# A change to a kernel

A Trainium2 kernel in Tile for eight cores. Each change is traced through the code before it is run; then its result is given, and at the end why.

## The reference

~~~python
import numpy as np
import jax
import jax.numpy as jnp
def _softmax(x, axis=-1):
    return jax.nn.softmax(x, axis=axis)
def _gelu(x):
    return jax.nn.gelu(x, approximate=True)
def _silu(x):
    return jax.nn.silu(x)
def _sigmoid(x):
    return jax.nn.sigmoid(x)
def _layernorm(x, axis=-1, eps=1e-05):
    m = jnp.mean(x, axis=axis, keepdims=True)
    v = jnp.var(x, axis=axis, keepdims=True)
    return (x - m) / jnp.sqrt(v + eps)
def _scatter_add(tgt, idx, src, axis=0):
    return tgt.at[idx].add(src)
def _segment_sum(src, seg, n):
    return jax.ops.segment_sum(src, seg, n)
kernel_name = 'mk_xattn_ffn_d1_seqx_r2_4e8f8d'
def setup_float32(seed: int=0):
    np.random.seed(seed)
    _w = jnp.asarray
    def _rec_inputs():
        import jax
        import jax.numpy as jnp
        _rk = jax.random.key(0)
        x = -0.0002928 + 1 * jax.random.normal(jax.random.fold_in(_rk, 1), (2, 2048, 512), jnp.float32)
        _lenS = 2048 - jax.random.randint(jax.random.fold_in(_rk, 7), (2,), 0, max(1, 2048 // 4) + 1, jnp.int32)
        _lenS2 = 77 - jax.random.randint(jax.random.fold_in(_rk, 8), (2,), 0, max(1, 77 // 4) + 1, jnp.int32)
        _ctx_1024P = jax.random.normal(jax.random.fold_in(_rk, 11), (2, 16, 512), jnp.float32)
        _ctx_1024c = jax.random.dirichlet(jax.random.fold_in(_rk, 511), 0.3 * jnp.ones((16,), jnp.float32), (2, 77))
        _ctx_1024t = jnp.einsum('bsk,bkd->bsd', _ctx_1024c, _ctx_1024P)
        _ctx_1024t = _ctx_1024t * jax.lax.rsqrt(jnp.mean(jnp.square(_ctx_1024t)) + 1e-12) * 0.953939
        ctx_1024 = -1.39393e-06 + 0.999914 * (_ctx_1024t + 0.3 * jax.random.normal(jax.random.fold_in(_rk, 611), (2, 77, 512), jnp.float32))
        return (x, ctx_1024)
    x, ctx_1024 = _rec_inputs()
    def _L0_xattn_setup():
        import jax, jax.numpy as jnp
        import numpy as np
        DIM = 512
        NUM_HEADS = 16
        HEAD_DIM = DIM // NUM_HEADS
        key = jax.random.key(0)
        ks = jax.random.split(key, 11)
        B, N, C = (2, 1024, DIM)
        s = 1.0 / np.sqrt(C)
        inp = {'q': jax.random.normal(ks[0], (B, N, C), jnp.float32), 'k': jax.random.normal(ks[1], (B, N, C), jnp.float32), 'v': jax.random.normal(ks[2], (B, N, C), jnp.float32), 'Wq': jax.random.normal(ks[3], (C, C), jnp.float32) * s, 'bq': jnp.zeros((C,), jnp.float32), 'Wk': jax.random.normal(ks[4], (C, C), jnp.float32) * s, 'bk': jnp.zeros((C,), jnp.float32), 'Wv': jax.random.normal(ks[5], (C, C), jnp.float32) * s, 'bv': jnp.zeros((C,), jnp.float32), 'Wo': jax.random.normal(ks[6], (C, C), jnp.float32) * s, 'bo': jnp.zeros((C,), jnp.float32)}
        return inp
    _L0_xattn_all = _L0_xattn_setup()
    _L0_xattn_in = {k: v for k, v in _L0_xattn_all.items() if k in ('Wq', 'bq', 'Wk', 'bk', 'Wv', 'bv', 'Wo', 'bo')}
    del _L0_xattn_all
    def _L0_ffn_setup():
        import jax, jax.numpy as jnp
        import numpy as np
        QMAX = 127.0
        def _ste_round(v):
            return v + jax.lax.stop_gradient(jnp.round(v) - v)
        def _act_fake_quant(x, clip_factor):
            scale = jax.nn.sigmoid(clip_factor) * jnp.max(jnp.abs(x)) / QMAX
            return jnp.clip(_ste_round(x / scale), -QMAX - 1.0, QMAX) * scale
        def _weight_fake_quant(w):
            scale = jnp.max(jnp.abs(w), axis=1, keepdims=True) / QMAX
            return jnp.clip(_ste_round(w / scale), -QMAX - 1.0, QMAX) * scale
        key = jax.random.key(0)
        k1, k2, k3, k4 = jax.random.split(key, 4)
        B, S, H, I = (8, 4096, 512, 1408)
        return {'x': jax.random.normal(k1, (B, S, H), dtype=jnp.float32), 'clip_x': jnp.full((1,), 4.0, dtype=jnp.float32), 'clip_down': jnp.full((1,), 4.0, dtype=jnp.float32), 'w_gate': jax.random.normal(k2, (I, H), dtype=jnp.float32) * 0.02, 'w_up': jax.random.normal(k3, (I, H), dtype=jnp.float32) * 0.02, 'w_down': jax.random.normal(k4, (H, I), dtype=jnp.float32) * 0.02}
    _L0_ffn_all = _L0_ffn_setup()
    _L0_ffn_in = {k: v for k, v in _L0_ffn_all.items() if k in ('clip_x', 'clip_down', 'w_gate', 'w_up', 'w_down')}
    del _L0_ffn_all
    return {'x': x, 'ctx_1024': ctx_1024, 'L0_xattn_Wq': _L0_xattn_in['Wq'], 'L0_xattn_bq': _L0_xattn_in['bq'], 'L0_xattn_Wk': _L0_xattn_in['Wk'], 'L0_xattn_bk': _L0_xattn_in['bk'], 'L0_xattn_Wv': _L0_xattn_in['Wv'], 'L0_xattn_bv': _L0_xattn_in['bv'], 'L0_xattn_Wo': _L0_xattn_in['Wo'], 'L0_xattn_bo': _L0_xattn_in['bo'], 'L0_ffn_clip_x': _L0_ffn_in['clip_x'], 'L0_ffn_clip_down': _L0_ffn_in['clip_down'], 'L0_ffn_w_gate': _L0_ffn_in['w_gate'], 'L0_ffn_w_up': _L0_ffn_in['w_up'], 'L0_ffn_w_down': _L0_ffn_in['w_down']}
def reference_float32(x, ctx_1024, L0_xattn_Wq, L0_xattn_bq, L0_xattn_Wk, L0_xattn_bk, L0_xattn_Wv, L0_xattn_bv, L0_xattn_Wo, L0_xattn_bo, L0_ffn_clip_x, L0_ffn_clip_down, L0_ffn_w_gate, L0_ffn_w_up, L0_ffn_w_down):
    import jax
    import jax.numpy as jnp
    def _L0_xattn_ref(q, k, v, Wq, bq, Wk, bk, Wv, bv, Wo, bo):
        import jax, jax.numpy as jnp
        import numpy as np
        DIM = 512
        NUM_HEADS = 16
        HEAD_DIM = DIM // NUM_HEADS
        B, Nq, C = q.shape
        Nkv = k.shape[1]
        H, D = (NUM_HEADS, HEAD_DIM)
        qh = (q @ Wq.T + bq).reshape(B, Nq, H, D).transpose(0, 2, 1, 3)
        kh = (k @ Wk.T + bk).reshape(B, Nkv, H, D).transpose(0, 2, 1, 3)
        vh = (v @ Wv.T + bv).reshape(B, Nkv, H, D).transpose(0, 2, 1, 3)
        scale = D ** (-0.5)
        attn = jax.nn.softmax(jnp.einsum('bhqd,bhkd->bhqk', qh, kh) * scale, axis=-1)
        out = jnp.einsum('bhqk,bhkd->bhqd', attn, vh)
        out = out.transpose(0, 2, 1, 3).reshape(B, Nq, C)
        return out @ Wo.T + bo
    def _L0_ffn_ref(x, clip_x, clip_down, w_gate, w_up, w_down):
        import jax, jax.numpy as jnp
        import numpy as np
        QMAX = 127.0
        def _ste_round(v):
            return v + jax.lax.stop_gradient(jnp.round(v) - v)
        def _act_fake_quant(x, clip_factor):
            scale = jax.nn.sigmoid(clip_factor) * jnp.max(jnp.abs(x)) / QMAX
            return jnp.clip(_ste_round(x / scale), -QMAX - 1.0, QMAX) * scale
        def _weight_fake_quant(w):
            scale = jnp.max(jnp.abs(w), axis=1, keepdims=True) / QMAX
            return jnp.clip(_ste_round(w / scale), -QMAX - 1.0, QMAX) * scale
        xq = _act_fake_quant(x, clip_x[0])
        gate = jnp.einsum('bsh,ih->bsi', xq, _weight_fake_quant(w_gate))
        up = jnp.einsum('bsh,ih->bsi', xq, _weight_fake_quant(w_up))
        h = _act_fake_quant(jax.nn.silu(gate) * up, clip_down[0])
        return jnp.einsum('bsi,hi->bsh', h, _weight_fake_quant(w_down))
    x = x + _L0_xattn_ref(_layernorm(x, axis=-1), ctx_1024, ctx_1024, L0_xattn_Wq, L0_xattn_bq, L0_xattn_Wk, L0_xattn_bk, L0_xattn_Wv, L0_xattn_bv, L0_xattn_Wo, L0_xattn_bo)
    x = x + _L0_ffn_ref(_layernorm(x, axis=-1), L0_ffn_clip_x, L0_ffn_clip_down, L0_ffn_w_gate, L0_ffn_w_up, L0_ffn_w_down)
    return x
_drawn_inputs = setup_float32
def setup_float32(seed=0):
    import zlib
    import numpy as np
    out = dict(_drawn_inputs(seed))
    spreads = {'L0_xattn_bq': (0.0, 0.32),
     'L0_xattn_bk': (0.0, 0.8),
     'L0_xattn_bv': (0.0, 0.1),
     'L0_xattn_bo': (0.0, 0.1)}
    factors = {}
    for name, (base, spread) in spreads.items():
        noise = np.random.default_rng([zlib.crc32(name.encode()), seed]).standard_normal(out[name].shape)
        drawn = base * np.exp(spread * noise) if base else spread * noise
        out[name] = jnp.asarray(drawn.astype(out[name].dtype))
    for name, factor in factors.items():
        out[name] = (out[name] * factor).astype(out[name].dtype)
    return out
def setup_inputs():
    return {k: jnp.asarray(v).astype(jnp.bfloat16) for k, v in setup_float32(0).items()}
def reference(**inputs):
    out = reference_float32(**{k: v.astype(jnp.float32) for k, v in inputs.items()})
    return jax.tree.map(lambda v: v.astype(jnp.bfloat16), out)
~~~

## The kernel

This version passes the check below. Lines that stand in the diff are not repeated here, as marked.

~~~python
from contextlib import ExitStack
import concourse.bass as bass
from concourse import mybir
from concourse.libnrt import PhysicalAddress, get_dma_mask_from_physical, logical_to_physical_core_id
from concourse.masks import make_identity
F32 = mybir.dt.float32
BF = mybir.dt.bfloat16
I8 = mybir.dt.int8
ALU = mybir.AluOpType
AF = mybir.ActivationFunctionType
X = mybir.AxisListType.X
ALL = ("core_a", "core_b", "hbm")
G8 = [list(range(8))]
NT = 11
NK = 77
def input_shard_spec():
    s = {"x": ("core_a", ("core_b", "hbm"), None), "ctx_1024": ("core_a", None, None)}
    for n in ("L0_xattn_Wq", "L0_xattn_Wk", "L0_xattn_Wv", "L0_xattn_Wo",
              "L0_ffn_w_gate", "L0_ffn_w_up", "L0_ffn_w_down"):
        s[n] = (ALL, None)
    return s
def kernel(tc, ins, outs):
    nc = tc.nc
    out = outs[0]
    with ExitStack() as es:
        sb = es.enter_context(tc.sbuf_pool(name="sb", bufs=1))
        wk = es.enter_context(tc.sbuf_pool(name="wk", bufs=2))
        es.enter_context(tc.manual_schedule(engines={mybir.EngineType.PE, mybir.EngineType.Activation,
                                                     mybir.EngineType.DVE, mybir.EngineType.Pool}))
# ... lines 30 to 36 stand in the diff
        def PA(shape, dt=F32):
            return ps.tile(shape, dt, name="pa", tag="a", bufs=4)
        def PS2(shape, dt=F32):
            return ps.tile(shape, dt, name="pb", tag="s", bufs=2)
        wA = S("wA", [128, 2, 512], BF)
        xt = S("xt", [128, 4, 512], BF)
        ctx = S("ctx", [NK, 512], BF)
        bqk = S("bqk", [8, 128], BF)
        bvb = S("bvb", [NK, 512], BF)
        bob = S("bob", [128, 512], BF)
        clip = S("clip", [128, 2], BF)
        wgu = S("wgu", [96, 4, 512], BF)
        wdn = S("wdn", [64, 1408], BF)
        xin = ins["x"].rearrange("b (t p) c -> p (b t) c", p=128)
        wg, wu = ins["L0_ffn_w_gate"], ins["L0_ffn_w_up"]
        nc.sync.dma_start(out=wA[0:64, 0], in_=ins["L0_xattn_Wk"][:, :])
# ... lines 53 to 73 stand in the diff
        make_identity(nc, idf[:])
        mh = S("mh", [128, 1])
# ... lines 76 to 87 stand in the diff
        WT = S("WT", [128, 2, 8, 512], BF)
        WKQ = WT[:, 0].rearrange("p r (j c k) -> p k c (r j)", c=4, k=2)
        WVO = WT[:, 1].rearrange("p r (c k j) -> p k c r j", c=4, k=2)
        payG = S("payG", [128, 16, 4, 2, NT], BF)
        payD = S("payD", [128, NT, 64], BF)
        wallG = S("wallG", [128, 8, 1408], BF)
        wallD = S("wallD", [128, 8, NT * 64], BF)
        WGU = wallG[:].rearrange("p r (q c k t) -> p k c t (r q)", q=16, c=4, k=2)
# ... lines 96 to 106 stand in the diff
        xb = S("xb", [128, 4, 512])
        scl = S("scl", [128, 8])
        winv = S("winv", [128, 8])
        mv, rs, xn = {}, {}, {}
        def ln_stats(t, src, dd):
            st = wk.tile([128, 6], F32, name="st")
            mv[t] = sb.tile([128, 3], F32, name=f"mv{dd}{t}")
            rs[t] = sb.tile([128, 2], F32, name=f"rs{dd}{t}")
            nc.vector.bn_stats(out=st[:], in_=src)
            nc.vector.bn_aggr(out=mv[t][:, 0:2], in_=st[:])
            nc.vector.tensor_scalar(out=mv[t][:, 2:3], in0=mv[t][:, 1:2], scalar1=1e-5, scalar2=None, op0=ALU.add)
        def ln_pow(t):
            nc.gpsimd.tensor_tensor(out=rs[t][:, 0:1], in0=mv[t][:, 2:3], in1=mh[:], op=ALU.pow)
        def ln1_norm(t):
            xn[t] = wk.tile([128, 512], BF, name="xn", bufs=4)
            nc.vector.tensor_scalar(out=xn[t][:], in0=xt[:, t], scalar1=mv[t][:, 0:1], scalar2=rs[t][:, 0:1],
                                    op0=ALU.subtract, op1=ALU.mult)
        def ln1_tr(t):
            p = PA([128, 4, 128], BF)
            for c in range(4):
                nc.tensor.transpose(p[:, c], xn[t][:, c * 128:(c + 1) * 128], idb[:])
            nc.scalar.copy(out=xnT[:, :, t * 128:(t + 1) * 128], in_=p[:])
        def watt(s):
            p = PA([128, 4, 128], BF)
            for c in range(4):
                nc.tensor.transpose(p[:, c], wA[:, s, c * 128:(c + 1) * 128], idb[:])
            if s == 0:
                nc.scalar.copy(out=payA[:, 0].rearrange("p (j c k) -> p c k j", c=4, k=2),
                               in_=p[:].rearrange("p c (k j) -> p c k j", k=2))
            else:
                nc.scalar.copy(out=payA[:, 1], in_=p[:].rearrange("p c f -> p (c f)"))
        def amax_w(s):
            n = 96 if s % 2 == 0 else 80
            nc.vector.tensor_reduce(out=amx[0:n, s:s + 1], in_=wgu[0:n, s], axis=X, op=ALU.max,
                                    apply_absolute_value=True)
        def inv_w(a, b):
            nc.vector.tensor_scalar(out=scl[:, a:b], in0=amx[:, a:b], scalar1=1.0 / 127.0, scalar2=None, op0=ALU.mult)
            nc.vector.reciprocal(out=winv[:, a:b], in_=scl[:, a:b])
        w8, wq = {}, {}
        def quant_w(s):
            n = 96 if s % 2 == 0 else 80
            w8[s] = wk.tile([96, 512], I8, name="w8")
            wq[s] = wk.tile([96, 512], BF, name="wq")
            nc.scalar.activation(out=w8[s][0:n], in_=wgu[0:n, s], func=AF.Copy, scale=winv[0:n, s:s + 1])
            nc.gpsimd.tensor_copy(out=wq[s][0:n], in_=w8[s][0:n])
        def tr_w(s):
            n = 96 if s % 2 == 0 else 80
            T0, nT = (0, 6) if s % 2 == 0 else (6, 5)
# ... lines 155 to 244 stand in the diff
            nc.vector.tensor_copy(out=nmaxT[:, t * 128:(t + 1) * 128], in_=p[:])
        eT = {}
        def scores(hf, dp):
# ... lines 248 to 373 stand in the diff
            m = S(name + "m", [128, 1])
            nc.vector.reduce_max(out=m[:], in_=col, axis=X)
            p = PA([128, 128])
            nc.tensor.matmul(p[:], lhsT=m[:].to_broadcast([128, 128]), rhs=idf[:], start=True, stop=True)
            m2 = S(name + "m2", [128, 1])
            nc.vector.reduce_max(out=m2[:], in_=p[:], axis=X)
            inc = cc.remote_dma_broadcast_einops(al[:], m2[:], remote_sem=cc.sems[5 + which],
                                                 repeat="R p f -> S p (R f)")
            cc.wait_inc(cc.sems[5 + which], inc, acquire=[al[:]])
            sc = S(name + "sc", [128, 1])
            iv = S(name + "iv", [128, 1])
            nc.vector.reduce_max(out=sc[:], in_=al[:], axis=X)
            nc.vector.tensor_scalar(out=sc[:], in0=sc[:], scalar1=kc[:, which:which + 1], scalar2=None, op0=ALU.mult)
            nc.vector.reciprocal(out=iv[:], in_=sc[:])
            return sc, iv
        sx, ix = global_scale(am2[:], 0, xal, "gx")
        xq = S("xq", [128, 4, 512], BF)
        x8 = [wk.tile([128, 512], I8, name="x8", bufs=4) for c in range(4)]
        for c in (1, 3):
            nc.scalar.activation(out=x8[c][:], in_=xT[c // 2][:, c % 2], func=AF.Copy, scale=ix[:])
        nc.vector.tensor_scalar(out=x8[0][:], in0=xT[0][:, 0], scalar1=ix[:], scalar2=None, op0=ALU.mult)
        nc.vector.tensor_copy(out=xq[:, 0], in_=x8[0][:])
        nc.vector.tensor_copy(out=xq[:, 1], in_=x8[1][:])
# ... lines 397 to 410 stand in the diff
            for k, pp in ((0, pg), (1, pu)):
                for c in range(4):
                    nc.tensor.matmul(pp[:], lhsT=WGU[:, k, c, T], rhs=xq[:, c], start=(c == 0), stop=(c == 3))
            sg = wk.tile([128, 512], F32, name="sg")
            nc.scalar.activation(out=sg[:], in_=pg[:], func=AF.Silu, scale=gsc[:, T, 0:1])
            nc.vector.scalar_tensor_tensor(out=hT[:, :, T], in0=pu[:].rearrange("p (t r) -> p t r", t=4),
                                           scalar=gsc[:, T, 1:2], in1=sg[:].rearrange("p (t r) -> p t r", t=4),
# ... lines 418 to 430 stand in the diff
        big = lt.tile([128, 8, 4, 512], BF, name="big")
        hq, h8 = {}, {}
        def quant_h(t):
            h8[t] = wk.tile([128, NT, 128], I8, name="h8")
            hq[t] = wk.tile([128, NT, 128], BF, name="hq")
            nc.vector.tensor_scalar(out=h8[t][:, 0:4], in0=hT[:, t, 0:4], scalar1=ih[:], scalar2=None, op0=ALU.mult)
            for a, b in ((4, 8), (8, 11)):
                nc.scalar.activation(out=h8[t][:, a:b], in_=hT[:, t, a:b], func=AF.Copy, scale=ih[:])
            for a, b in ((0, 4), (4, 8), (8, 11)):
                nc.vector.tensor_copy(out=hq[t][:, a:b], in_=h8[t][:, a:b])
        def down(t):
            for hf in range(2):
                cols = slice(hf * 256, hf * 256 + 256)
                p = PA([128, 256])
                for T in range(NT):
                    nc.tensor.matmul(p[:], lhsT=hq[t][:, T], rhs=WDN[:, T, 4 * hf:4 * hf + 4],
                                     start=(T == 0), stop=(T == NT - 1))
                yt = wk.tile([128, 256], F32, name="yt")
                nc.vector.tensor_tensor(out=yt[:], in0=p[:], in1=swh[:, cols], op=ALU.mult)
                nc.vector.tensor_tensor(out=y[:, t, cols], in0=yt[:], in1=x1[:, t, cols], op=ALU.add)
        quant_h(0)
        nc.vector.tensor_scalar(out=swh[:], in0=swd[:], scalar1=sh[:], scalar2=None, op0=ALU.mult)
        quant_h(1)
        down(0)
        quant_h(2)
        down(1)
        quant_h(3)
        down(2)
        down(3)
        ov = out.rearrange("b (r t p) (h c) -> t h p (b r) c", t=4, p=128, h=2)
        bv = big[:].rearrange("p r t (h c) -> p r t h c", h=2)
        yv = y[:].rearrange("p t (h c) -> p t h c", h=2)
        with tc.collective(replica_groups=G8, shared_outs=[big[:]], sems=8) as c2:
            for arm in tc.SwitchCoreId([mybir.EngineType.Pool, mybir.EngineType.SP], n=256):
                base = arm.logical - arm.logical % 8
                rank = arm.logical % 8
                def phys(r):
                    return PhysicalAddress.from_phys(
                        logical_to_physical_core_id((base % 128) + r, (arm.logical // 128) % 4, trn_type="TRN2"))
                tgt = phys(0)
                mask = get_dma_mask_from_physical(arm.pa.phys, tgt.phys)
                for i in range(8):
                    c2.remote_dma(bv[:, rank, i // 2, i % 2], yv[:, i // 2, i % 2], remote_sem=c2.sems[i],
                                  pid=tgt.pnc, routing_id=tgt.rid, dma_engine_mask=mask)
                if rank == 0:
                    tot = sum(bin(get_dma_mask_from_physical(phys(r).phys, tgt.phys)).count("1") for r in range(8))
                    for i in range(8):
                        c2.wait_inc(c2.sems[i], tot, acquire=[bv[:, :, i // 2, i % 2]])
                    for i in range(8):
                        nc.sync.dma_start(out=ov[i // 2, i % 2], in_=bv[:, :, i // 2, i % 2])
~~~

## The check

Each version is built for the chip and then run in the instruction-level simulator with its race detector on. The run must end, and the outputs must be finite and agree with the reference within bounds. A version can fail by a data race, a semaphore race, a deadlock, NaN or inf, wrong values, a read of memory that it has not written, or a refusal by the build. The simulator fills memory that was never written with NaN and refuses most reads of bytes that still belong to an earlier tile. Tile gives a tile its slot at its first write; tiles of one tag take their slots in the order in which the code first writes them, while other ready work may be reordered; a deadlock over slots is found when the kernel is built.

## Change 1, to the kernel above

~~~diff
--- before.py
+++ after.py
@@ -30,7 +30,7 @@
         ps = es.enter_context(tc.psum_pool(name="ps", bufs=4))
         ea = ExitStack()
         at = ea.enter_context(tc.sbuf_pool(name="at", bufs=1))
-        attn = {"wA", "ctx", "payA", "WT", "xnT", "QT", "kbd", "V", "nmax", "nmaxT", "oT", "ctxT", "bvb", "bob", "xt",
+        attn = {"wA", "ctx", "payA", "WT", "xnT", "QT", "kT", "Vx", "nmax", "nmaxT", "ctxT", "bvb", "bob", "xt",
                 "sel"}
         def S(name, shape, dt=F32):
             return (at if name in attn else sb).tile(shape, dt, name=name)
@@ -53,21 +53,22 @@
         nc.scalar.dma_start(out=wA[64:128, 0], in_=ins["L0_xattn_Wq"][:, :])
         nc.sync.dma_start(out=xt[:, 0], in_=xin[:, 0])
         nc.scalar.dma_start(out=xt[:, 1], in_=xin[:, 1])
+        nc.scalar.preload_act_table(AF.Exp)
         nc.sync.dma_start(out=wA[0:64, 1], in_=ins["L0_xattn_Wv"][:, :])
-        nc.scalar.dma_start(out=wA[64:128, 1], in_=ins["L0_xattn_Wo"][:, :])
+        nc.sync.dma_start(out=wA[64:128, 1], in_=ins["L0_xattn_Wo"][:, :])
         nc.sync.dma_start(out=xt[:, 2:4], in_=xin[:, 2:4])
+        nc.sync.dma_start(out=ctx[:], in_=ins["ctx_1024"][0, :, :])
+        nc.sync.dma_start(out=bqk[0:4], in_=ins["L0_xattn_bq"].rearrange("(t p) -> t p", p=128))
+        nc.sync.dma_start(out=bqk[4:8], in_=ins["L0_xattn_bk"].rearrange("(t p) -> t p", p=128))
         nc.sync.dma_start(out=wgu[:, 0], in_=wg[0:96, :])
         nc.sync.dma_start(out=wgu[0:80, 1], in_=wg[96:176, :])
         nc.sync.dma_start(out=wgu[:, 2], in_=wu[0:96, :])
         nc.sync.dma_start(out=wgu[0:80, 3], in_=wu[96:176, :])
-        nc.sync.dma_start(out=wdn[:], in_=ins["L0_ffn_w_down"][:, :])
-        nc.sync.dma_start(out=ctx[:], in_=ins["ctx_1024"][0, :, :])
-        nc.sync.dma_start(out=bqk[0:4], in_=ins["L0_xattn_bq"].rearrange("(t p) -> t p", p=128))
-        nc.sync.dma_start(out=bqk[4:8], in_=ins["L0_xattn_bk"].rearrange("(t p) -> t p", p=128))
         nc.sync.dma_start(out=bvb[:], in_=ins["L0_xattn_bv"][:].partition_broadcast(NK))
         nc.sync.dma_start(out=bob[:], in_=ins["L0_xattn_bo"][:].partition_broadcast(128))
         nc.sync.dma_start(out=clip[:, 0:1], in_=ins["L0_ffn_clip_x"][:].partition_broadcast(128))
         nc.sync.dma_start(out=clip[:, 1:2], in_=ins["L0_ffn_clip_down"][:].partition_broadcast(128))
+        nc.sync.dma_start(out=wdn[:], in_=ins["L0_ffn_w_down"][:, :])
         idf = S("idf", [128, 128])
         idb = S("idb", [128, 128], BF)
         make_identity(nc, idb[:])
@@ -76,12 +77,14 @@
         nc.vector.memset(mh[:], -0.5)
         amx = S("amx", [128, 8])
         nc.vector.memset(amx[:], 1.0)
-        kbd = S("kbd", [128, 4, 4 * NK], BF)
-        nc.vector.memset(kbd[:], 0.0)
         nmax = S("nmax", [128, 4, 4, 32], BF)
         nc.vector.memset(nmax[:], 0.0)
-        onesb = S("onesb", [NK, 32], BF)
-        nc.vector.memset(onesb[:], 1.0)
+        onesf = S("onesf", [1, 128])
+        nc.vector.memset(onesf[:], 1.0)
+        Vx = S("Vx", [NK, 16, 33], BF)
+        nc.vector.memset(Vx[:], 1.0)
+        warm = S("warm", [128, 512], BF)
+        nc.vector.memset(warm[:], 0.0)
         selr = S("selr", [128, 4])
         sel = S("sel", [128, 4, NK], BF)
         payA = S("payA", [128, 2, 512], BF)
@@ -96,11 +99,13 @@
         WDN = wallD[:].rearrange("p r (t c) -> p t r c", t=NT)
         sct = S("sct", [8, 16, 8])
         sca = S("sca", [8, 8, 128])
+        sdt = S("sdt", [1, 64])
+        sda = S("sda", [1, 8, 64])
         xal = S("xal", [128, 8])
         hal = S("hal", [128, 8])
         cx = ExitStack()
         cc = cx.enter_context(tc.collective(
-            replica_groups=G8, shared_outs=[WT[:, 0], WT[:, 1], sca[:], wallG[:], wallD[:], xal[:], hal[:]], sems=7))
+            replica_groups=G8, shared_outs=[WT[:, 0], WT[:, 1], sca[:], wallG[:], wallD[:], xal[:], hal[:], sda[:]], sems=8))
         def bcast(i, dst, src):
             return cc.remote_dma_broadcast_einops(dst, src, remote_sem=cc.sems[i], repeat="R p f -> S p R f")
         xnT = S("xnT", [128, 4, 512], BF)
@@ -155,90 +160,58 @@
             p = PA([128, 4, 96], BF)
             for c in range(4):
                 nc.tensor.transpose(p[:, c, 0:n], wq[s][0:n, c * 128:(c + 1) * 128], idb[0:n, 0:n])
-            nc.vector.tensor_copy(out=payG[:, :, :, s // 2, T0:T0 + nT].rearrange("p q c t -> p c t q"),
-                                  in_=p[:, :, 0:n].rearrange("p c (t q) -> p c t q", q=16))
-        watt(0)
-        ln_stats(0, xt[:, 0], "a")
-        ln_pow(0)
-        i0 = bcast(0, WT[:, 0], payA[:, 0])
-        watt(1)
-        ln_stats(1, xt[:, 1], "a")
-        ln_pow(1)
-        i1 = bcast(1, WT[:, 1], payA[:, 1])
-        ln1_norm(0)
-        ln1_tr(0)
-        ln_stats(2, xt[:, 2], "a")
-        ln_pow(2)
-        ln1_norm(1)
-        ln1_tr(1)
-        ln_stats(3, xt[:, 3], "a")
-        ln_pow(3)
-        ln1_norm(2)
-        ln1_tr(2)
-        amax_w(0)
-        ln1_norm(3)
-        ln1_tr(3)
-        amax_w(1)
-        inv_w(0, 2)
-        quant_w(0)
-        quant_w(1)
-        amax_w(2)
-        amax_w(3)
-        inv_w(2, 4)
-        quant_w(2)
-        tr_w(0)
-        quant_w(3)
-        tr_w(1)
-        nc.vector.tensor_reduce(out=amx[0:64, 4:5], in_=wdn[:], axis=X, op=ALU.max, apply_absolute_value=True)
-        inv_w(4, 8)
-        wd8 = S("wd8", [64, 1408], I8)
-        wdq = S("wdq", [64, NT, 128], BF)
-        nc.scalar.activation(out=wd8[:], in_=wdn[:], func=AF.Copy, scale=winv[0:64, 4:5])
-        tr_w(2)
-        tr_w(3)
-        nc.gpsimd.tensor_copy(out=wdq[:].rearrange("p t (r q) -> p r t q", r=8),
-                              in_=wd8[:].rearrange("p (r t q) -> p r t q", r=8, t=NT))
-        cc.wait_inc(cc.sems[0], i0, acquire=[WT[:, 0]])
-        cc.wait_inc(cc.sems[1], i1, acquire=[WT[:, 1]])
+            nc.scalar.copy(out=payG[:, :, :, s // 2, T0:T0 + nT].rearrange("p q c t -> p c t q"),
+                           in_=p[:, :, 0:n].rearrange("p c (t q) -> p c t q", q=16))
+        def warm_pe(n):
+            p = PS2([128, 2, 512])
+            for i in range(n):
+                nc.tensor.matmul(p[:, 0], lhsT=idb[:], rhs=warm[:], start=True, stop=True)
         bcol = S("bcol", [128, 8])
-        p = PA([128, 8], BF)
-        nc.tensor.transpose(p[:], bqk[:], idb[0:8, 0:8])
-        nc.vector.tensor_copy(out=bcol[:], in_=p[:])
         ctxT = S("ctxT", [128, 4, NK], BF)
-        p = PA([128, 4, NK + 1], BF)
-        for c in range(4):
-            nc.tensor.transpose(p[:, c, 0:NK], ctx[:, c * 128:(c + 1) * 128], idb[0:NK, 0:NK])
-        nc.vector.tensor_copy(out=ctxT[:], in_=p[:, :, 0:NK])
-        nc.vector.reduce_sum(out=selr[:], in_=idf[:].rearrange("p (g j) -> p j g", j=32)[:, 0:4, :], axis=X)
-        nc.vector.tensor_copy(out=sel[:], in_=selr[:].unsqueeze(2).to_broadcast([128, 4, NK]))
-        p = PA([128, 4, NK])
-        for d in range(4):
-            for c in range(4):
-                nc.tensor.matmul(p[:, d], lhsT=WKQ[:, 0, c, d * 128:(d + 1) * 128], rhs=ctxT[:, c],
-                                 start=(c == 0), stop=(c == 3))
-        for g in range(4):
-            r = slice(32 * g, 32 * g + 32)
-            nc.vector.tensor_tensor(out=kbd[r, :, g * NK:(g + 1) * NK], in0=p[r],
-                                    in1=bcol[r, 4:8].unsqueeze(2).to_broadcast([32, 4, NK]), op=ALU.add)
+        kT = S("kT", [128, 4, NK], BF)
         QT = S("QT", [128, 4, 512], BF)
-        for d in range(4):
-            p = PA([128, 512])
-            for c in range(4):
-                nc.tensor.matmul(p[:], lhsT=WKQ[:, 1, c, d * 128:(d + 1) * 128], rhs=xnT[:, c],
-                                 start=(c == 0), stop=(c == 3))
-            nc.scalar.activation(out=QT[:, d], in_=p[:], func=AF.Identity, bias=bcol[:, d:d + 1], scale=1.0)
         ec = S("ec", [128, 2])
         kc = S("kc", [128, 2])
-        nc.scalar.activation(out=ec[:], in_=clip[:], func=AF.Exp, scale=-1.0)
         nmaxT = S("nmaxT", [128, 512], BF)
-        oT = S("oT", [128, 4, 512], BF)
-        V = S("V", [NK, 512], BF)
+        def bias_cols():
+            p = PA([128, 8], BF)
+            nc.tensor.transpose(p[:], bqk[:], idb[0:8, 0:8])
+            nc.vector.tensor_copy(out=bcol[:], in_=p[:])
+        def ctx_tr():
+            p = PA([128, 4, NK + 1], BF)
+            for c in range(4):
+                nc.tensor.transpose(p[:, c, 0:NK], ctx[:, c * 128:(c + 1) * 128], idb[0:NK, 0:NK])
+            nc.vector.tensor_copy(out=ctxT[:], in_=p[:, :, 0:NK])
+        def k_proj():
+            p = PA([128, 4, NK])
+            for d in range(4):
+                for c in range(4):
+                    nc.tensor.matmul(p[:, d], lhsT=WKQ[:, 0, c, d * 128:(d + 1) * 128], rhs=ctxT[:, c],
+                                     start=(c == 0), stop=(c == 3))
+            nc.vector.tensor_tensor(out=kT[:], in0=p[:], in1=bcol[:, 4:8].unsqueeze(2).to_broadcast([128, 4, NK]),
+                                    op=ALU.add)
+        def v_proj():
+            p = PA([NK, 512])
+            for c in range(4):
+                nc.tensor.matmul(p[:], lhsT=ctxT[:, c], rhs=WVO[:, 0, c], start=(c == 0), stop=(c == 3))
+            nc.vector.tensor_tensor(out=Vx[:, :, 0:32], in0=p[:].rearrange("k (h d) -> k h d", d=32),
+                                    in1=bvb[:].rearrange("k (h d) -> k h d", d=32), op=ALU.add)
+        def q_proj(hf):
+            rows = slice(hf * 256, hf * 256 + 256)
+            for d in range(4):
+                p = PA([128, 256])
+                for c in range(4):
+                    nc.tensor.matmul(p[:], lhsT=WKQ[:, 1, c, d * 128:(d + 1) * 128], rhs=xnT[:, c, rows],
+                                     start=(c == 0), stop=(c == 3))
+                nc.scalar.activation(out=QT[:, d, rows], in_=p[:], func=AF.Identity, bias=bcol[:, d:d + 1], scale=1.0)
         def row_max(t):
-            for d in range(4):
+            for g in range(4):
+                r = slice(32 * g, 32 * g + 32)
                 p = PA([128, 4, NK])
-                nc.tensor.matmul(p[:].rearrange("p g k -> p (g k)"), lhsT=QT[:, d, t * 128:(t + 1) * 128],
-                                 rhs=kbd[:, d], start=True, stop=True)
-                nc.vector.tensor_reduce(out=nmax[:, t, :, d], in_=p[:], axis=X, op=ALU.max, negate=True)
+                for d in range(4):
+                    nc.tensor.matmul(p[:, d], lhsT=QT[r, d, t * 128:(t + 1) * 128], rhs=kT[r, d],
+                                     start=True, stop=True)
+                nc.vector.tensor_reduce(out=nmax[:, t, g, 0:4], in_=p[:], axis=X, op=ALU.max, negate=True)
         def max_tr(t):
             p = PA([128, 128], BF)
             nc.tensor.transpose(p[:], nmax[:, t].rearrange("p g j -> p (g j)"), idb[:])
@@ -248,126 +221,176 @@
             rows = slice(hf * 256, hf * 256 + 256)
             sp = [PS2([NK, 2, 2, 256]) for _ in range(2)]
             eT[hf, dp] = [wk.tile([NK, 2, 2, 256], BF, name=f"eT{i}") for i in range(2)]
-            for dd in range(2):
-                d = 2 * dp + dd
-                for g in range(4):
-                    r = slice(32 * g, 32 * g + 32)
-                    nc.tensor.matmul(sp[g // 2][:, g % 2, dd], lhsT=kbd[r, d, g * NK:(g + 1) * NK],
-                                     rhs=QT[r, d, rows], start=True, stop=False)
-                for g in range(4):
-                    r = slice(32 * g, 32 * g + 32)
-                    nc.tensor.matmul(sp[g // 2][:, g % 2, dd], lhsT=sel[r, d], rhs=nmaxT[r, rows],
-                                     start=False, stop=True)
             for i in range(2):
+                for dd in range(2):
+                    d = 2 * dp + dd
+                    for g in (2 * i, 2 * i + 1):
+                        r = slice(32 * g, 32 * g + 32)
+                        nc.tensor.matmul(sp[i][:, g % 2, dd], lhsT=kT[r, d], rhs=QT[r, d, rows],
+                                         start=True, stop=False)
+                    for g in (2 * i, 2 * i + 1):
+                        r = slice(32 * g, 32 * g + 32)
+                        nc.tensor.matmul(sp[i][:, g % 2, dd], lhsT=sel[r, d], rhs=nmaxT[r, rows],
+                                         start=False, stop=True)
                 nc.scalar.activation(out=eT[hf, dp][i][:], in_=sp[i][:], func=AF.Exp, scale=float(32 ** -0.5))
-        def attend(hf, dp):
-            rows = slice(hf * 256, hf * 256 + 256)
-            av = PA([128, 2, 256])
-            sm = PA([128, 2, 256])
-            for dd in range(2):
-                d = 2 * dp + dd
-                for g in range(4):
-                    r = slice(32 * g, 32 * g + 32)
-                    e = eT[hf, dp][g // 2]
-                    nc.tensor.matmul(sm[r, dd], lhsT=onesb[:], rhs=e[:, g % 2, dd],
-                                     start=True, stop=True, tile_position=(0, 32 * g))
-            for dd in range(2):
-                d = 2 * dp + dd
-                for g in range(4):
-                    r = slice(32 * g, 32 * g + 32)
-                    e = eT[hf, dp][g // 2]
-                    h = 4 * d + g
-                    nc.tensor.matmul(av[r, dd], lhsT=V[:, h * 32:h * 32 + 32], rhs=e[:, g % 2, dd],
-                                     start=True, stop=True, tile_position=(0, 32 * g))
-            rec = wk.tile([128, 2, 256], F32, name="rec")
-            nc.vector.reciprocal(out=rec[:], in_=sm[:])
-            nc.vector.tensor_tensor(out=oT[:, 2 * dp:2 * dp + 2, rows], in0=av[:], in1=rec[:], op=ALU.mult)
+        o = {}
+        def attend(t, dp):
+            p = PA([128, 8, 33])
+            if dp == 0:
+                o[t] = wk.tile([128, 16, 32], BF, name="o")
+            for hh in range(8):
+                dd, g = hh // 4, hh % 4
+                e = eT[t // 2, dp][g // 2]
+                nc.tensor.matmul(p[:, hh], lhsT=e[:, g % 2, dd, (t % 2) * 128:(t % 2) * 128 + 128],
+                                 rhs=Vx[:, 8 * dp + hh], start=True, stop=True)
+            rec = wk.tile([128, 8], F32, name="rec")
+            nc.vector.reciprocal(out=rec[:], in_=p[:, :, 32])
+            nc.vector.tensor_tensor(out=o[t][:, 8 * dp:8 * dp + 8], in0=p[:, :, 0:32],
+                                    in1=rec[:].unsqueeze(2).to_broadcast([128, 8, 32]), op=ALU.mult)
+        oT = {}
+        def o_tr(t):
+            p = PA([128, 4, 128], BF)
+            of = o[t][:].rearrange("p h d -> p (h d)")
+            for c in range(4):
+                nc.tensor.transpose(p[:, c], of[:, c * 128:(c + 1) * 128], idb[:])
+            oT[t] = wk.tile([128, 4, 128], BF, name="oT")
+            nc.scalar.copy(out=oT[t][:], in_=p[:])
         x1 = S("x1", [128, 4, 512])
         am2 = S("am2", [128, 4])
         xn2 = {}
+        junk = S("junk", [128, 512], BF)
         def wo(t):
             p = PA([128, 512])
             for d in range(4):
-                nc.tensor.matmul(p[:], lhsT=oT[:, d, t * 128:(t + 1) * 128], rhs=WVO[:, 1, d],
-                                 start=(d == 0), stop=(d == 3))
-            nc.vector.tensor_tensor(out=x1[:, t], in0=p[:], in1=xb[:, t], op=ALU.add)
-            ln_stats(t, x1[:, t], "b")
-            ln_pow(t)
-        def ln2(t, on_act):
+                nc.tensor.matmul(p[:], lhsT=oT[t][:, d], rhs=WVO[:, 1, d], start=(d == 0), stop=(d == 3))
+            m = S(f"m{t}", [128, 6])
+            mv[t] = m
+            nc.vector.scalar_tensor_tensor(out=x1[:, t], in0=p[:], scalar=1.0, in1=xb[:, t],
+                                           op0=ALU.mult, op1=ALU.add, accum_out=m[:, 0:1])
+            nc.scalar.activation(out=junk[:], in_=x1[:, t], func=AF.Square, accum_out=m[:, 1:2])
+        def ln2(t):
+            m = mv[t]
+            nc.vector.tensor_scalar(out=m[:, 2:3], in0=m[:, 0:1], scalar1=1.0 / 512.0, scalar2=None, op0=ALU.mult)
+            nc.vector.tensor_tensor(out=m[:, 5:6], in0=m[:, 2:3], in1=m[:, 2:3], op=ALU.mult)
+            nc.vector.tensor_scalar(out=m[:, 5:6], in0=m[:, 5:6], scalar1=-1.0, scalar2=1e-5, op0=ALU.mult,
+                                    op1=ALU.add)
+            nc.vector.scalar_tensor_tensor(out=m[:, 3:4], in0=m[:, 1:2], scalar=1.0 / 512.0, in1=m[:, 5:6],
+                                           op0=ALU.mult, op1=ALU.add)
+            nc.gpsimd.tensor_tensor(out=m[:, 4:5], in0=m[:, 3:4], in1=mh[:], op=ALU.pow)
             xn2[t] = wk.tile([128, 512], F32, name="xn2", bufs=4)
-            if on_act:
-                nc.vector.scalar_tensor_tensor(out=rs[t][:, 1:2], in0=mv[t][:, 0:1], scalar=-1.0, in1=rs[t][:, 0:1],
-                                               op0=ALU.mult, op1=ALU.mult)
-                nc.scalar.activation(out=xn2[t][:], in_=x1[:, t], func=AF.Identity, scale=rs[t][:, 0:1],
-                                     bias=rs[t][:, 1:2])
-            else:
-                nc.vector.tensor_scalar(out=xn2[t][:], in0=x1[:, t], scalar1=mv[t][:, 0:1], scalar2=rs[t][:, 0:1],
-                                        op0=ALU.subtract, op1=ALU.mult)
+            nc.vector.scalar_tensor_tensor(out=m[:, 5:6], in0=m[:, 2:3], scalar=-1.0, in1=m[:, 4:5],
+                                           op0=ALU.mult, op1=ALU.mult)
+            nc.scalar.activation(out=xn2[t][:], in_=x1[:, t], func=AF.Identity, scale=m[:, 4:5], bias=m[:, 5:6])
         def ln2_max(t):
             nc.vector.tensor_reduce(out=am2[:, t:t + 1], in_=xn2[t][:], axis=X, op=ALU.max,
                                     apply_absolute_value=True)
+        watt(0)
+        ln_stats(0, xt[:, 0], "a")
+        ln_pow(0)
+        i0 = bcast(0, WT[:, 0], payA[:, 0])
+        watt(1)
+        ln_stats(1, xt[:, 1], "a")
+        ln_pow(1)
+        ln1_norm(0)
+        ln1_tr(0)
+        ln_stats(2, xt[:, 2], "a")
+        ln_pow(2)
+        i1 = bcast(1, WT[:, 1], payA[:, 1])
+        ln1_norm(1)
+        ln1_tr(1)
+        bias_cols()
+        ctx_tr()
+        warm_pe(7)
+        ln_stats(3, xt[:, 3], "a")
+        ln_pow(3)
+        ln1_norm(2)
+        cc.wait_inc(cc.sems[0], i0, acquire=[WT[:, 0]])
+        cc.wait_inc(cc.sems[1], i1, acquire=[WT[:, 1]])
+        nc.vector.reduce_sum(out=selr[:], in_=idf[:].rearrange("p (g j) -> p j g", j=32)[:, 0:4, :], axis=X)
+        k_proj()
+        q_proj(0)
+        ln1_norm(3)
+        ln1_tr(2)
+        ln1_tr(3)
+        nc.vector.tensor_copy(out=sel[:], in_=selr[:].unsqueeze(2).to_broadcast([128, 4, NK]))
+        amax_w(0)
+        amax_w(1)
+        inv_w(0, 2)
         row_max(0)
-        p = PA([NK, 512])
-        for c in range(4):
-            nc.tensor.matmul(p[:], lhsT=ctxT[:, c], rhs=WVO[:, 0, c], start=(c == 0), stop=(c == 3))
-        nc.vector.tensor_tensor(out=V[:], in0=p[:], in1=bvb[:], op=ALU.add)
+        q_proj(1)
+        quant_w(0)
+        quant_w(1)
+        amax_w(2)
         row_max(1)
         max_tr(0)
         max_tr(1)
-        p = PA([128, NT, 64], BF)
-        for T in range(NT):
-            nc.tensor.transpose(p[:, T], wdq[:, T], idb[0:64, 0:64])
-        nc.vector.tensor_copy(out=payD[:], in_=p[:])
+        scores(0, 0)
+        amax_w(3)
+        inv_w(2, 4)
+        quant_w(2)
+        quant_w(3)
+        tr_w(0)
+        tr_w(1)
+        row_max(2)
+        v_proj()
+        scores(0, 1)
+        tr_w(2)
+        tr_w(3)
         p = PA([8, 128])
         nc.tensor.transpose(p[:], scl[:], idf[:])
         nc.vector.tensor_copy(out=sct[:].rearrange("s q t -> s t q"), in_=p[:].rearrange("s (t q) -> s t q", q=16))
         i2 = bcast(2, sca[:], sct[:].rearrange("s q t -> s (q t)"))
         i3 = bcast(3, wallG[:], payG[:].rearrange("p q c k t -> p (q c k t)"))
-        i4 = bcast(4, wallD[:], payD[:].rearrange("p t c -> p (t c)"))
         for t in range(4):
             nc.gpsimd.tensor_tensor(out=xb[:, t], in0=xt[:, t], in1=bob[:], op=ALU.add)
-        scores(0, 0)
-        row_max(2)
-        scores(0, 1)
-        attend(0, 0)
         row_max(3)
         max_tr(2)
         max_tr(3)
+        attend(0, 0)
+        attend(1, 0)
         scores(1, 0)
         attend(0, 1)
+        o_tr(0)
+        attend(1, 1)
+        o_tr(1)
         scores(1, 1)
         wo(0)
         wo(1)
-        ln2(0, False)
+        attend(2, 0)
+        attend(3, 0)
+        ln2(0)
+        ln2(1)
+        nc.scalar.activation(out=ec[:], in_=clip[:], func=AF.Exp, scale=-1.0)
+        nc.vector.tensor_scalar(out=ec[:], in0=ec[:], scalar1=1.0, scalar2=None, op0=ALU.add)
+        nc.vector.reciprocal(out=ec[:], in_=ec[:])
+        nc.vector.tensor_scalar(out=kc[:], in0=ec[:], scalar1=1.0 / 127.0, scalar2=None, op0=ALU.mult)
+        attend(2, 1)
+        o_tr(2)
+        attend(3, 1)
+        o_tr(3)
         ln2_max(0)
-        ln2(1, False)
         ln2_max(1)
-        attend(1, 0)
+        xT = [PS2([128, 2, 512]) for _ in range(2)]
+        def tr2(t):
+            for c in range(4):
+                nc.tensor.transpose(xT[c // 2][:, c % 2, t * 128:(t + 1) * 128], xn2[t][:, c * 128:(c + 1) * 128],
+                                    idf[:])
+        wo(2)
+        wo(3)
+        tr2(0)
+        tr2(1)
         cc.wait_inc(cc.sems[2], i2, acquire=[sca[:]])
         scol = S("scol", [128, NT, 2])
         p = PA([128, NT, 2])
         for T in range(NT):
-            s, o = (0, T) if T < 6 else (1, T - 6)
-            nc.tensor.matmul(p[:, T], lhsT=sca[:].rearrange("s r (q t) -> s t (r q)", t=8)[:, o],
+            s, k = (0, T) if T < 6 else (1, T - 6)
+            nc.tensor.matmul(p[:, T], lhsT=sca[:].rearrange("s r (q t) -> s t (r q)", t=8)[:, k],
                              rhs=idf[0:8, s:s + 3:2], start=True, stop=True)
-        nc.vector.tensor_copy(out=scol[:], in_=p[:])
-        nc.vector.tensor_scalar(out=ec[:], in0=ec[:], scalar1=1.0, scalar2=None, op0=ALU.add)
-        nc.vector.reciprocal(out=ec[:], in_=ec[:])
-        nc.vector.tensor_scalar(out=kc[:], in0=ec[:], scalar1=1.0 / 127.0, scalar2=None, op0=ALU.mult)
-        attend(1, 1)
-        xT = [PS2([128, 2, 512]) for _ in range(2)]
-        def tr2(t):
-            for c in range(4):
-                nc.tensor.transpose(xT[c // 2][:, c % 2, t * 128:(t + 1) * 128], xn2[t][:, c * 128:(c + 1) * 128],
-                                    idf[:])
-        tr2(0)
-        tr2(1)
-        wo(2)
-        wo(3)
-        ln2(2, True)
-        ln2(3, True)
+        ln2(2)
+        ln2(3)
         ln2_max(2)
         ln2_max(3)
+        nc.scalar.copy(out=scol[:], in_=p[:])
         tr2(2)
         tr2(3)
         def global_scale(col, which, al, name):
@@ -397,14 +420,18 @@
         nc.vector.tensor_scalar(out=x8[2][:], in0=xT[1][:, 0], scalar1=ix[:], scalar2=None, op0=ALU.mult)
         nc.vector.tensor_copy(out=xq[:, 2], in_=x8[2][:])
         nc.vector.tensor_copy(out=xq[:, 3], in_=x8[3][:])
+        nc.scalar.preload_act_table(AF.Silu)
         gsc = S("gsc", [128, NT, 2])
         nc.vector.tensor_scalar(out=gsc[:], in0=scol[:], scalar1=sx[:], scalar2=None, op0=ALU.mult)
         cc.wait_inc(cc.sems[3], i3, acquire=[wallG[:]])
-        cc.wait_inc(cc.sems[4], i4, acquire=[wallD[:]])
         ea.close()
         lt = es.enter_context(tc.sbuf_pool(name="lt", bufs=1, reuse_waits="tile"))
         hT = lt.tile([128, 4, NT, 128], F32, name="hT")
         am3 = S("am3", [128, NT])
+        wd8 = S("wd8", [64, 1408], I8)
+        wdq = S("wdq", [64, NT, 128], BF)
+        swd = S("swd", [128, 512])
+        inc = {}
         for T in range(NT):
             pg = PA([128, 512])
             pu = PA([128, 512])
@@ -418,13 +445,32 @@
                                            op0=ALU.mult, op1=ALU.mult)
             nc.vector.tensor_reduce(out=am3[:, T:T + 1], in_=hT[:, :, T], axis=mybir.AxisListType.XY, op=ALU.max,
                                     apply_absolute_value=True)
+            if T < 2:
+                nc.vector.tensor_reduce(out=amx[0:64, 4 + T:5 + T], in_=wdn[:, T * 704:T * 704 + 704], axis=X,
+                                        op=ALU.max, apply_absolute_value=True)
             if T == 1:
-                swd = S("swd", [128, 512])
+                nc.vector.tensor_tensor(out=amx[0:64, 4:5], in0=amx[0:64, 4:5], in1=amx[0:64, 5:6], op=ALU.max)
+                inv_w(4, 5)
+                nc.scalar.activation(out=wd8[:], in_=wdn[:], func=AF.Copy, scale=winv[0:64, 4:5])
+                nc.gpsimd.tensor_copy(out=wdq[:].rearrange("p t (r q) -> p r t q", r=8),
+                                      in_=wd8[:].rearrange("p (r t q) -> p r t q", r=8, t=NT))
+            if T == 4:
+                p = PS2([128, NT, 64], BF)
+                for k in range(NT):
+                    nc.tensor.transpose(p[:, k], wdq[:, k], idb[0:64, 0:64])
+                nc.scalar.copy(out=payD[:], in_=p[:])
+                p = PS2([1, 64])
+                nc.tensor.transpose(p[:], scl[0:64, 4:5], idf[0:64, 0:64])
+                nc.scalar.copy(out=sdt[:], in_=p[:])
+                inc[7] = bcast(7, sda[:], sdt[:])
+                inc[4] = bcast(4, wallD[:], payD[:].rearrange("p t c -> p (t c)"))
+            if T == 8:
+                cc.wait_inc(cc.sems[7], inc[7], acquire=[sda[:]])
                 p = PS2([128, 512])
-                nc.tensor.matmul(p[:], lhsT=idf[0:8, 4:5].to_broadcast([8, 128]),
-                                 rhs=sca[:].rearrange("s r (q t) -> s r t q", t=8)[:, :, 0:4], start=True, stop=True)
+                nc.tensor.matmul(p[:], lhsT=onesf[:], rhs=sda[:].rearrange("o r c -> o (r c)"), start=True, stop=True)
                 nc.scalar.copy(out=swd[:], in_=p[:])
         sh, ih = global_scale(am3[:], 1, hal, "gh")
+        cc.wait_inc(cc.sems[4], inc[4], acquire=[wallD[:]])
         cx.close()
         swh = S("swh", [128, 512])
         y = S("y", [128, 4, 512], BF)
~~~

### Trace

1. Hunk by hunk.
   - Pool set: `kbd`, `V`, `oT` leave `attn`; `kT`, `Vx` enter.
   - Loads: DMAs reordered, `wdn` last, Exp table preload.
   - Constants: `kbd` and `onesb` memsets go; `onesf`, `Vx`, `warm` memsets come.
   - Collective: `sdt`, `sda` added, `sems=8`.
   - Setup body: `tr_w` evacuates on ACT; projections become functions; early `wdn` quantisation and `inv_w(4, 8)` removed.
   - `row_max` uses `kT` per row group; `scores` goes per `i`; `attend` is per 128 rows with a 33rd ones column; new `o`, `oT` in `wk`; `wo`/`ln2` use sums.
   - New main order; `scol` evacuated on ACT later.
   - FFN loop: `wdn` handled at T=0, 1, 4, 8 with sems 7 and 4; `cc.wait_inc(cc.sems[4]...)` moves to before `cx.close()`.

2. Do the constants cover new reads? `Vx` is memset to 1.0 over [77,16,33], and `v_proj` overwrites `0:32`, so column 32 stays 1. `warm` and `onesf` are memset whole. `warm_pe` writes only a PS2 tile that nobody reads. Each is closed by its own memset.

3. `row_max(t)`: for g=0 a PA tile [128,4,77] fp32 is 1232 bytes, one bank. Its four matmuls all use partitions 0-31; g=3 uses 96-127 in a different tile. Do different row tiles meet in one bank? No: `p = PA([128, 4, NK])` stands inside the g loop. `nmax[:, t, g, 0:4]` puts max for d at row 32g+d after the transpose, which matches `sel[r, d]`.

4. `scores`: sp[i] is [77,2,2,256] fp32, 4096 bytes, two banks, and `g % 2` picks the bank. For i=0, g=0 goes to bank 0 and g=1 to bank 1. Each bank receives one row group only, first kT then sel with `start=False`. The dd=1 start clears bank bits when dd=0 is already complete. Values stay right.

5. `attend(0,0)`: p is [128,8,33] fp32, 1056 bytes. Head index 8*dp+hh equals 4*d+g with d=2*dp+dd. The e slice for t=1 is columns 128-255. For t=3 it is eT[1,dp], the same columns. The reciprocal reads column 32, the softmax sum. Matches.

6. Slots. eT: [0,0] and [0,1] fill two; [1,0] needs attend(0,0) and attend(1,0), both earlier in the order; [1,1] needs attend(0,1) and attend(1,1), also earlier. `o[2]` follows o_tr(0), `o[3]` follows o_tr(1). `oT[2]` follows wo(0), `oT[3]` follows wo(1). The `scol` PSUM tile stays live across ln2(2), ln2(3), but no PA tile is created before `nc.scalar.copy(out=scol[:], in_=p[:])`. The xT pair comes after scores(1,1)'s exps. No slot cycle is seen.

7. `ln2`: m0 sum, m1 sum of squares; m2 = mean; m5 = 1e-5 - mean²; m3 = m1/512 + m5 = var + eps; m4 = power -0.5; m5 = -mean*rstd. Every column is written before its read. The arithmetic is correct.

8. Removed `inv_w(4, 8)`: who writes `scl[:, 4:8]` now? `scl = S("scl", [128, 8])` has no memset in any printed line; `amx` is memset to 1.0. The writers before the broadcast are `inv_w(0, 2)`, which writes `scl[:, 0:2]`, and `inv_w(2, 4)`, which writes `scl[:, 2:4]`. `inv_w(4, 5)` comes only in the FFN loop at T == 1, and columns 5-7 are never written.

9. Who reads them? After tr_w(3): `nc.tensor.transpose(p[:], scl[:], idf[:])` reads all eight columns on 128 partitions, into `p = PA([8, 128])`. Program order on PE and DVE puts this before the FFN loop, so columns 4-7 are bytes never written under this tile, 4 x 4 bytes per partition. In the earlier version `inv_w(4, 8)` filled all four columns from `amx`. The read is on every core and every schedule.

10. Do the bad columns stay harmless? Output row s of the transpose comes from column s, so rows 4-7 are NaN. The copy to `sct` takes all 8 rows and `bcast(2, ...)` spreads them to `sca`. The scol matmul contracts over all 8 partitions: lhsT is `sca[...][:, k]`, rhs `idf[0:8, s:s+3:2]`, which holds zeros at rows 4-7. NaN times 0 is NaN, so every `scol` value, then `gsc`, `sg` and `hT`, would be NaN. The stray columns are therefore not hidden downstream either.

11. Remaining places. At T == 4, `scl[0:64, 4:5]` is written at T == 1 by `inv_w(4, 5)`. `sda` flattens to [1,512] in r*64+c order, equal to the old (r, t, q) order, and K=1 with `onesf` [1,128] broadcasts it. The PSUM tile copied to `payD` is 1408 bytes in one bank. `wallD` is first read in `down`, after the moved wait on sems[4]. Whether the broadcast helper takes one partition is not printed; the Trainium skill does not say. Space: sb and wk together grow by roughly 5 KiB, while the sb, wk and lt tiles total near 185 KiB against the roughly 208 KiB that the Trainium skill's SBUF page calls usable, so there is room.

12. Weighing. The one certain fault is the PE transpose of `scl[:]` with columns 4-7 never written. It is met before the attention output and does not depend on timing. NaN in `scol` and the output is its consequence, so the first failure should be the read of unwritten memory, with NaN as the other face of the same fault. The forecast is a failure at that transpose.

Verdict before the run: it reads memory that it has not written, or goes out of bounds (chance of passing: 3 in 100).

### Result

The version produced NaN or inf.

~~~text
concourse.bass_interp.WorkerFailure: Worker process crashed during simulation: 1 (exit code 1), 2 (exit code 1), 3 (exit code 1), 4 (exit code 1), 6 (exit code 1), 7 (exit code 1), 8 (exit code 1)
Worker 1 raised bass_rust.NonfiniteError: pa_527 has 512 nan elements, 50%
(The other workers' errors are in this exception's `raised`, and on stderr.)
~~~

## Trying a fix

Steps 8 to 10 found this fault. `pa_527` fits `p = PA([8, 128])`: 1024 elements, of which rows 4-7 hold 4 x 128 = 512, the 50% reported. `scl[:, 4:8]` needs finite values before that transpose; `amx` already holds ones for them.

~~~diff
--- before.py
+++ after.py
@@ -327,5 +327,5 @@
         scores(0, 0)
         amax_w(3)
-        inv_w(2, 4)
+        inv_w(2, 8)
         quant_w(2)
         quant_w(3)
~~~

`inv_w(2, 8)` fills columns 2-7 from `amx`, whose columns 4-7 are still 1.0, so rows 4-7 become 1/127 and meet zeros of `idf` in the `scol` matmul. The later `inv_w(4, 5)` replaces column 4 after the transpose has read it. No tile or instruction is added. The remaining risk is in what the stop hid: the one-partition `sda` broadcast and the new FFN steps, which trace correctly. Chance of passing: 84 in 100.

The patched version passed the check.

The pass confirms that giving columns 4 to 7 a value before the transpose removes the failure, in the simulator; the patched version was not run on a chip. The patch cures the fault: it restores a missing write. It adds no instruction and gives up nothing of the change, since `inv_w(4, 5)` still sets the real `wdn` scale at `T == 1`. Column 4 until then, and columns 5 to 7 throughout, are filler.

## Why change 1 failed

The deciding rule is the check's NaN fill of memory that was never written. Before the change, `inv_w(4, 8)` protected the transpose by giving columns 4 to 7 of `scl` values from `amx`. Any finite value serves there, because the `scol` matmuls multiply rows 4 to 7 of `sca` by zeros of `idf`.

On a chip, finite leftover bytes would drop out against those zeros, so only the checker objects; leftover bits that happened to encode NaN or inf would still spread through `scol` (not run).

The trace in hindsight. The cause was right, but the kind of failure named first was not. Steps 8 and 9 decided it: the missing writer, then the transpose that reads all eight columns. Step 10 foresaw the NaN rows that the run reported.

Step 12 is false in "the first failure should be the read of unwritten memory, with NaN as the other face": the printed error is a `NonfiniteError` on `pa_527`, and it names no refused read.

The patched version differs only in the columns that one `inv_w` call covers, so its pass settles step 11's doubt about the one-partition broadcast of `sdt`, and shows that the tiles fit, as far as build and simulator go. The run showed no second fault.

To carry over. When a change delays, narrows or removes a write, find every read that covers the bytes it filled, whole-tile reads such as a transpose included, and check that each of those bytes has a writer before the read. A later multiplication by zero does not remove NaN.
